# A change to a kernel

A Trainium2 kernel in raw Bass. Each change is traced through the code before it is run; then its result is given, and at the end why.

## The inputs

The reference program's inputs, by name, type and shape:

~~~text
x: float32 [4, 1024, 1024]
fside_BxSxS_0: float32 [4, 1024, 1024]
cond_512: float32 [4, 256]
L0_cond_w: float32 [1024]
L0_cond_u: float32 [1024]
L0_ffn_weight: float32 [1024, 1024]
L0_ffn_bias: float32 [1024]
~~~

## The kernel

This version passes the check below.

~~~python
from contextlib import ExitStack
import concourse.bass as bass
from concourse import mybir
from concourse.alu_op_type import AluOpType as ALU
P = 128
F32 = mybir.dt.float32
F16 = mybir.dt.float16
BF16 = mybir.dt.bfloat16
ACT = mybir.ActivationFunctionType
AX = mybir.AxisListType
E30 = 10686474581524.463
CAP = 30.0
DEN_MIN = 1e-8
LN_BIAS = 2.0 ** -60
S_MIN = 2.0 ** -40
HI_SCALE = 2.0 ** -4
LO_GAIN = 2.0 ** 14
SIGN = 0.5
TINY = 2.0 ** -126
TINY_GAIN = 2.0 ** 24
SEED = 2
def bi_wkv_binary_ffn(nc, x, k, cond, w, u, weight, bias, out):
    B, T, C = x.shape
    CT = C // P
    TT = T // P
    H = 512
    NH = T // H
    TH = H // P
    N = B * CT
    LAG = CT + 1
    TD = cond.shape[1]
    LAST = N - CT
    NO = 4
    SOON = N - 6
    NX = 3
    PLAIN = range(TT // 2 + 1, TT)
    assert T == C and NH == 2 and CT == 8 and N == 32
    MORE = {19: 23, 20: 25, 21: 28, 22: 30, 23: 32, 24: 32, 25: 36, 26: 39, 27: 42, 28: 45}
    def made(n):
        return 0 if n < LAG else 2 * LAST if n > N - 4 else MORE.get(n, 2 * (n - LAG + 1))
    CLEARED = {23: 32, 25: 35, 26: 38, 27: 41, 28: 44, 29: 47}
    def cleared(n):
        if n < LAG or n >= N - 2:
            return 0 if n < LAG else 2 * LAST
        return CLEARED.get(n, made(n) if made(n) == made(n - 1) else made(n) - 1)
    copied = {u - 1: n for n in range(N) for u in range(cleared(n - 1), cleared(n))}
    copied[2 * LAST - 1] = N - 2
    copied[4 * CT - 1] = LAST
    copied[4 * CT + 1] = LAST + 2
    added = []
    for m in range(LAST):
        n = copied[2 * m + 1] + 1
        while added.count(n) >= (2 if n >= N - 4 else 1) or added and n < added[-1]:
            n += 1
        added.append(n)
    assert added[-1] < N
    def summed(n):
        return [m for m in range(LAST) if added[m] == n]
    def tile_of(a, n):
        return a.rearrange("b (q p) (c f) -> b c p q f", p=P, f=P)[n // CT, n % CT]
    with ExitStack() as ctx:
        def sb(name, shape, dt=F32):
            return ctx.enter_context(nc.sbuf_tensor(name, shape, dt))
        def ps(name, shape, dt=F32):
            return ctx.enter_context(nc.psum_tensor(name, shape, dt))
        def sem(name):
            return ctx.enter_context(nc.semaphore(name))
        k_nat = [sb(f"k_nat{p}", [P, TT, P]) for p in range(2)]
        x_nat = [sb(f"x_nat{p}", [P, TT, P]) for p in range(NX)]
        pair = [sb(f"pair{p}", [P, 2, T]) for p in range(2)]
        ek = [a[:, 0, :] for a in pair]
        ekv = [a[:, 1, :] for a in pair]
        euk = [sb(f"euk{p}", [P, T]) for p in range(2)]
        own = [sb(f"own{p}", [P, T]) for p in range(2)]
        rec = [sb(f"rec{p}", [P, T]) for p in range(2)]
        wkv = [sb(f"wkv{p}", [P, T]) for p in range(2)]
        y_fm = [sb(f"y_fm{p}", [P, T]) for p in range(2)]
        o_nat = [sb(f"o_nat{p}", [P, TT, P]) for p in range(NO)]
        x_end = sb("x_end", [P, TT - 2, C])
        orow = sb("orow", [P, C])
        y_start = sb("y_start", [P, 2])
        acts = sb("acts", [P, 2, 2 * CT, T], F16)
        sgn = sb("sgn", [P, CT, C], F16)
        w_nat = y_fm
        junk = o_nat[2][:, :, :].rearrange("p q f -> p (q f)")
        park = [acts[:, 0, i, :].bitcast(F32) for i in range(CT)]
        s_nat = [o_nat[p][:, 0:TT // 2, :].rearrange("p q f -> p (q f)").bitcast(F16) for p in range(2)]
        ident = sb("ident", [P, P])
        ident16 = sb("ident16", [P, P], F16)
        rows = sb("rows", [3 * CT, P])
        wub = sb("wub", [P, 3 * CT])
        cond4 = sb("cond4", [B, TD])
        csum = sb("csum", [B, 1])
        ecs = sb("ecs", [P, B])
        tf1 = sb("tf1", [P, B])
        tf = sb("tf", [P, B])
        half = sb("half", [P, B])
        gain = sb("gain", [P, B])
        ew = sb("ew", [P, CT])
        eew = sb("eew", [P, CT])
        dec = sb("dec", [P, N])
        onem = sb("onem", [P, N])
        scl = sb("scl", [P, N])
        back = sb("back", [P, N])
        ucol = sb("ucol", [P, N])
        bcol = sb("bcol", [P, N])
        asum = sb("asum", [P, CT])
        oscale = sb("oscale", [P, N])
        lnb = sb("lnb", [P, 1])
        two = sb("two", [P, 1])
        tiny = sb("tiny", [P, 1])
        cap = sb("cap", [P, 1])
        lscl = sb("lscl", [P, N])
        iscl = sb("iscl", [P, N])
        capped = sb("capped", [P, N])
        kT = ps("kT", [P, T])
        sT = ps("sT", [P, T])
        prod = ps("prod", [P, NH, H])
        yT = ps("yT", [P, TH, P])
        cols = ps("cols", [P, H])
        cols_ps = cols[:, 0:2 * N].rearrange("p (a n) -> p a n", a=2)
        dec_ps, back_ps = cols_ps[:, 0, :], cols_ps[:, 1, :]
        wT = prod[:, 0, :].bitcast(F16).rearrange("p (c f) -> p c f", c=CT)
        wub_ps = yT[:, :, :].rearrange("p q f -> p (q f)")[:, 0:3 * CT]
        csum_ps = prod[:, 1, 0:B]
        s_par, s_cond, s_id, s_rows, s_wub, s_csum, s_every, s_ew, s_eew, s_ecs, s_const, s_ucol, s_dve, s_osc, s_gain = (
            sem(a) for a in ("s_par", "s_cond", "s_id", "s_rows", "s_wub", "s_csum", "s_every", "s_ew", "s_eew", "s_ecs",
                             "s_const", "s_ucol", "s_dve", "s_osc", "s_gain"))
        k_in, w_in, num_in = ([sem(f"{a}{p}") for p in range(2)] for a in ("k_in", "w_in", "num_in"))
        x_in = [sem(f"x_in{p}") for p in range(NX)]
        k_first = [sem(f"k_first{i}") for i in range(NH)]
        s_head, s_scl, s_lscl, s_capped = (sem(a) for a in ("s_head", "s_scl", "s_lscl", "s_capped"))
        o_out = [sem(f"o_out{p}") for p in range(NO)]
        x_out = [sem(f"x_out{b}") for b in range(B - 1)]
        t_in = {j: sem(f"t_in{j}") for j in PLAIN}
        t_out = [sem(f"t_out{q}") for q in range(TT)]
        b_in = [sem(f"b_in{q}") for q in range(TT)]
        s_tail, s_plain, s_soon = sem("s_tail"), sem("s_plain"), sem("s_soon")
        st = {a: sem("d_" + a) for a in (
            "kT", "below", "expE", "expU", "sig", "sT", "clamp", "val", "own", "Fd", "Fn", "starts", "yd", "yn", "den",
            "ln", "rec", "chk", "two", "inv", "gate", "base", "hi", "hib", "lo",
            "prod", "ev", "yT", "yc", "abs", "sgn", "wT", "wTc", "orow", "orow_sb", "early", "early_sb", "soon", "nat", "weighed", "joined", "scaled", "whole",
            "res", "prior_hi", "prior_hib", "prior_lo", "last_den", "last_ln", "last_rec", "last_chk", "last_inv", "last_gate",
            "last_base", "last_hi", "last_hib", "last_lo")}
        def seed(eng, *steps):
            for a in steps:
                eng.sem_inc(st[a], SEED)
        def done(eng, a, n):
            eng.wait_ge(st[a], n + 1 + SEED)
        def k_landed(eng, n):
            eng.wait_ge(k_in[n % 2], (n - 1 if n % 2 else n - 2) * 8 + 16)
        def landed(eng, sems, n, p):
            eng.wait_ge(sems[p], (n - p) * 8 + 16)
        def x_landed(eng, n):
            eng.wait_ge(x_in[n % NX], n // NX * 16 + 16)
        def flags(n):
            return dict(wt=int(n < CT), nxt=int(n + 1 < N), nxt3=int(n + 3 < N),
                        mid=int(1 <= n), low=int(2 <= n), late=int(LAG <= n))
        def run(step):
            for n in range(N):
                step(n, n % 2, **flags(n))
        yT_flat = yT[:, :, :].rearrange("p q f -> p (q f)")
        bank = [kT[:, 0:H], kT[:, H:T], prod[:, 0, :], yT_flat, prod[:, 1, :], cols[:, :], sT[:, H:T], sT[:, 0:H]]
        park_bank = [prod[:, 0, :], prod[:, 1, :], prod[:, 0, :], yT_flat, prod[:, 1, :], prod[:, 0, :], yT_flat,
                     prod[:, 1, :]]
        def made_in(u):
            return yT_flat if u == 4 * CT else prod[:, u % 2, :]
        def time_half(i):
            return slice(H, T) if i == 0 else slice(0, H)
        def x_of(n):
            return x_end[:, n - SOON, :].rearrange("p (q f) -> p q f", q=TT) if n >= SOON else x_nat[n % NX][:, :, :]
        def o_tail(j):
            if 3 <= j < TT - 2:
                return x_end[:, j - 3, :]
            if j == TT - 1:
                return x_end[:, 3, :]
            a = x_nat[(j + 2) % NX] if j < 3 else k_nat[0]
            return a[:, :, :].rearrange("p q f -> p (q f)")
        def rows_of(j):
            q = (j + TT // 2) % TT
            return slice(q * P, (q + 1) * P)
        def natural(a, j):
            return a[B - 1, rows_of(j), :]
        block = ctx.enter_context(nc.Block())
        @block.sync
        def _(sp):
            for i, a in enumerate((w, u, bias)):
                sp.dma_start(rows[i * CT:(i + 1) * CT, :], a.rearrange("(c p) -> c p", p=P)).then_inc(s_par, 16)
            sp.dma_start(cond4[:, :], cond).then_inc(s_cond, 16)
            sp.wait_ge(s_par, 48)
            sp.wait_ge(s_cond, 16)
            sp.dma_start(k_nat[1][:, :, :], tile_of(k, 1)).then_inc(k_in[1], 16)
            def load_x(n):
                sp.dma_start(x_nat[n % NX][:, :, :], tile_of(x, n)).then_inc(x_in[n % NX], 16)
            def load_tail(j):
                sp.wait_ge(b_in[j], 16)
                sp.dma_start(o_tail(j), natural(out, j)).then_inc(t_in[j], 16)
            def fill(b, q):
                t = slice(q * P, (q + 1) * P)
                sp.dma_start(out[b, t, :], x[b, t, :]).then_inc(x_out[b], 16)
            def fill_last(j):
                sp.dma_start(natural(out, j), natural(x, j)).then_inc(t_out[j], 16)
            load_x(0)
            load_x(1)
            def step(n, p, wt, nxt, nxt3, mid, low, late):
                if wt:
                    done(sp, "sgn", n - 2)
                    done(sp, "abs", n - 2)
                    sp.dma_start(w_nat[p][:, :], weight.rearrange("(o p) i -> o p i", p=P)[n])\
                      .then_inc(w_in[p], 16)
                if n == 0:
                    load_x(2)
                if nxt3:
                    done(sp, "kT", n + 1)
                    sp.dma_start(k_nat[1 - p][:, :, :], tile_of(k, n + 3)).then_inc(k_in[1 - p], 16)
                if mid and n + 2 < SOON:
                    done(sp, "sT", n - 1)
                    load_x(n + 2)
                if 4 <= n < 10:
                    sp.dma_start(x_of(SOON + n - 4), tile_of(x, SOON + n - 4)).then_inc(s_soon, 16)
                if n == N - 2:
                    done(sp, "sT", N - 4)
                    load_tail(5)
                    done(sp, "kT", N - 2)
                    load_tail(6)
                if n == N - 1:
                    done(sp, "sT", N - 3)
                    load_tail(7)
                if 1 <= n <= 3 * TT:
                    fill((n - 1) // TT, (n - 1) % TT)
                if 1 <= n <= TT:
                    fill_last(n - 1)
            run(step)
            for j in PLAIN:
                for h in range(NH):
                    done(sp, "res", 2 * j + h)
                    if j == TT - 1:
                        sp.dma_start(natural(out, j)[:, h * H:(h + 1) * H], o_tail(j)[:, h * H:(h + 1) * H])\
                          .then_inc(s_plain, 16)
                if j < TT - 1:
                    sp.dma_start(natural(out, j), o_tail(j)).then_inc(s_plain, 16)
            sp.wait_ge(s_plain, 16 * len(PLAIN) + 16)
            for p in range(NO):
                sp.wait_ge(o_out[p], 16 * len(range(p, LAST, NO)))
            sp.wait_ge(s_tail, 16 * (TT - len(PLAIN)))
        @block.gpsimd
        def _(pool):
            seed(pool, "chk", "inv", "base", "lo")
            pool.memset(ident[:, :], 1.0).then_inc(s_id, 1)
            pool.wait_ge(s_id, 1)
            pool.affine_select(out=ident[:, :], in_=ident[:, :], compare_op=ALU.is_equal, fill=0.0, base=0,
                               pattern=[[-1, P]], channel_multiplier=1).then_inc(s_id, 1)
            def low_half(n, p):
                done(pool, "hib", n)
                pool.tensor_tensor(acts[:, 1, n % (2 * CT), :], wkv[p][:, :], rec[p][:, :], ALU.subtract)\
                    .then_inc(st["lo"], 1)
            def biases(j):
                pool.wait_ge(t_out[j], 16)
                pool.dma_start(natural(out, j), bias.unsqueeze(0).to_broadcast([P, C]), accum_op=ALU.add)\
                    .then_inc(b_in[j], 16)
            def store(m):
                done(pool, "yc", 2 * m + 1)
                pool.wait_ge(x_out[m // CT], 16 * TT)
                pool.dma_start(tile_of(out, m), o_nat[m % NO][:, :, :], accum_op=ALU.add)\
                    .then_inc(o_out[m % NO], 16)
            def step(n, p, wt, nxt, nxt3, mid, low, late):
                W, R = wkv[1 - p][:, :], rec[1 - p][:, :]
                if mid:
                    done(pool, "yn", n - 1)
                    pool.dma_start(ekv[1 - p], own[1 - p][:, :], accum_op=ALU.add).then_inc(num_in[1 - p], 16)
                if 3 <= n < TT + 3:
                    biases(n - 3)
                ready = summed(n)
                if ready:
                    done(pool, "val", n)
                    store(ready[0])
                if mid:
                    done(pool, "rec", n - 1)
                    done(pool, "lo", n - 3)
                    pool.tensor_tensor(W, euk[1 - p][:, :], R, ALU.mult).then_inc(st["chk"], 1)
                for m in ready[1:]:
                    store(m)
                first = n % CT == 1 or n == N - 1
                if low and first:
                    low_half(n - 2, p)
                if mid:
                    done(pool, "two", n - 1)
                    pool.tensor_tensor(W, W, R, ALU.mult).then_inc(st["inv"], 1)
                if low and not first:
                    low_half(n - 2, p)
                if n == N - 1:
                    done(pool, "yn", n)
                    pool.dma_start(ekv[p], own[p][:, :], accum_op=ALU.add).then_inc(num_in[p], 16)
                if mid:
                    done(pool, "gate", n - 1)
                    landed(pool, num_in, n - 1, 1 - p)
                    pool.tensor_tensor(W, W, ekv[1 - p], ALU.mult).then_inc(st["base"], 1)
            run(step)
            def join(i):
                j, o = TT // 2 + i // 2, slice(i % 2 * H, (i % 2 + 1) * H)
                pool.tensor_tensor(park[i], park[i], orow[:, o], ALU.mult).then_inc(st["weighed"], 1)
                pool.wait_ge(st["weighed"], i - 1)
                pool.wait_ge(t_in[j], 16)
                pool.tensor_tensor(o_tail(j)[:, o], o_tail(j)[:, o], park[i], ALU.add).then_inc(st["joined"], 1)
            pool.wait_ge(st["last_base"], 2)
            pool.wait_ge(st["orow_sb"], 1)
            pool.wait_ge(st["early_sb"], CT)
            join(2)
            for j in range(TT - len(PLAIN)):
                join(3 + j)
                done(pool, "res", 2 * j + 1)
                pool.wait_ge(b_in[j], 16)
                pool.dma_start(natural(out, j), o_tail(j), accum_op=ALU.add).then_inc(s_tail, 16)
        @block.tensor
        def _(pe):
            seed(pe, "kT", "sT", "prod", "yT", "wT")
            def turn(dst, src, what, one):
                for q in range(src):
                    ins = pe.transpose(dst(q), what(q), one)
                return ins
            def k_turn(n, p):
                k_landed(pe, n)
                done(pe, "own", n - 1)
                turn(lambda q: kT[:, q * P:(q + 1) * P], TT, lambda q: k_nat[p][:, q, :],
                     ident[:, :]).then_inc(st["kT"], 1)
            def s_turn(n):
                if n < SOON:
                    done(pe, "sig", n)
                else:
                    pe.wait_ge(st["soon"], n - SOON + 1)
                done(pe, "gate", n - 1)
                turn(lambda q: sT[:, q * P:(q + 1) * P], TT, lambda q: x_of(n)[:, q, :],
                     ident[:, :]).then_inc(st["sT"], 1)
            def product(u, tiles):
                m, h = u // 2, u % 2
                for c in tiles:
                    for part, view in enumerate((sgn[:, :, :], sgn[:, :, :].bitcast(BF16))):
                        ins = pe.matmul(made_in(u), view[:, c, m % CT * P:m % CT * P + P],
                                        acts[:, part, m // CT % 2 * CT + c, h * H:(h + 1) * H],
                                        start=(part == 0 and c == 0), stop=(part == 1 and c == CT - 1))
                return ins
            def part(u, lo, hi):
                done(pe, "lo", u // (2 * CT) * CT + hi - 1)
                product(u, range(lo, hi))
            def rest(u):
                done(pe, "lo", u // (2 * CT) * CT + CT - 1)
                product(u, range(CT - 1, CT)).then_inc(st["prod"], 1)
            def unit(u):
                done(pe, "lo", u // (2 * CT) * CT + CT - 1)
                done(pe, "ev", u - 2)
                product(u, range(CT)).then_inc(st["prod"], 1)
            def turned(u):
                if 0 <= u < 2 * LAST:
                    done(pe, "ev", u)
                    done(pe, "yc", u - 1)
                    turn(lambda q: yT[:, q, :], TH,
                         lambda q: y_fm[u // 2 % 2][:, u % 2 * H + q * P:u % 2 * H + (q + 1) * P],
                         ident[:, :]).then_inc(st["yT"], 1)
            def begun(i):
                done(pe, "lo", N - 6)
                across(TT + i, park_bank[i], range(CT - 5), True, False)
                done(pe, "lo", N - 5)
                across(TT + i, park_bank[i], range(CT - 5, CT - 4), False, True).then_inc(st["early"], 1)
            def across(v, dst, tiles, begin, end):
                for c in tiles:
                    for part, view in enumerate((sgn[:, :, :], sgn[:, :, :].bitcast(BF16))):
                        ins = pe.matmul(dst, acts[:, part, LAST // CT % 2 * CT + c, rows_of(v // 2)],
                                        view[:, c, v % 2 * H:(v % 2 + 1) * H],
                                        start=(begin and part == 0 and c == tiles[0]),
                                        stop=(end and part == 1 and c == tiles[-1]))
                return ins
            pe.wait_ge(s_id, 2)
            pe.wait_ge(s_par, 48)
            pe.transpose(wub_ps, rows[:, :], ident[0:3 * CT, 0:3 * CT]).then_inc(s_rows, 1)
            pe.wait_ge(s_csum, 1)
            pe.matmul(csum_ps, csum[:, 0:1].to_broadcast([B, P]), ident[0:B, 0:B], start=True, stop=True)\
              .then_inc(s_every, 1)
            for i in range(NH):
                pe.wait_ge(k_first[i], 16)
                for q in range(i * TH, (i + 1) * TH):
                    ins = pe.transpose(kT[:, q * P:(q + 1) * P], k_nat[0][:, q, :], ident[:, :])
                ins.then_inc(s_head if i == 0 else st["kT"], 1)
            def step(n, p, wt, nxt, nxt3, mid, low, late):
                if n >= N - 2:
                    s_turn(n - 1)
                if n == N - 2:
                    done(pe, "ev", 2 * LAST - 2)
                    begun(0)
                    k_turn(n + 1, 1 - p)
                    turned(2 * LAST - 1)
                    begun(1)
                    pe.wait_ge(st["early_sb"], 1)
                    begun(2)
                    done(pe, "yc", 2 * LAST - 1)
                    begun(3)
                    pe.wait_ge(st["early_sb"], 2)
                    begun(4)
                    pe.wait_ge(st["early_sb"], 3)
                    begun(5)
                if n == N - 1:
                    pe.wait_ge(st["early_sb"], 4)
                    begun(6)
                    pe.wait_ge(st["early_sb"], 5)
                    begun(7)
                if n >= N - 2:
                    return
                units = list(range(made(n - 1), made(n)))
                sooner = N - 6 <= n
                if sooner:
                    s_turn(n - 1)
                first = n % CT == 1 and n >= LAG
                ahead = n == LAST
                split = units[0:3 if n == LAST + 1 else 2] if first else ()
                if first and n != LAST + 1:
                    done(pe, "ev", units[0] - 2)
                    part(units[0], 0, CT - 1)
                elif units and not first:
                    unit(units[0])
                if mid and not sooner:
                    s_turn(n - 1)
                if ahead:
                    turned(made(n) - 1)
                    for u in (made(n) + 1, made(n) + 2):
                        part(u, 0, CT - 2)
                if nxt:
                    k_turn(n + 1, 1 - p)
                if ahead:
                    done(pe, "yc", made(n) - 1)
                    part(made(n), 0, CT - 2)
                    for u in range(made(n), made(n) + 3):
                        part(u, CT - 2, CT - 1)
                if first and n != LAST + 1:
                    done(pe, "ev", units[1] - 2)
                    part(units[1], 0, CT - 1)
                if first:
                    rest(units[0])
                if n == LAST + 1:
                    rest(units[1])
                    rest(units[2])
                    turned(units[0])
                    unit(units[3])
                    turned(units[1])
                    units = ()
                if n == LAST + 2:
                    turned(units[0] - 2)
                for u in units[0:1]:
                    turned(u - 1)
                for u in units[1:]:
                    if u in split:
                        rest(u)
                    else:
                        unit(u)
                    turned(u - 1)
                if wt:
                    done(pe, "sgn", n)
                    done(pe, "wTc", n - 1)
                    turn(lambda c: wT[:, c, :], CT, lambda c: s_nat[p][:, c * P:(c + 1) * P],
                         ident16[:, :]).then_inc(st["wT"], 1)
                if not wt and not late:
                    done(pe, "wTc", CT - 1)
                    pe.wait_ge(s_osc, 1)
                    turn(lambda c: prod[:, c // TH, c % TH * P:(c % TH + 1) * P], CT,
                         lambda c: oscale[:, LAST + c:LAST + c + 1].to_broadcast([P, P]),
                         ident[:, :]).then_inc(st["orow"], 1)
                    pe.wait_ge(st["orow_sb"], 1)
            run(step)
            done(pe, "own", N - 1)
            done(pe, "lo", N - 4)
            for v in (0, 1):
                across(v, bank[v], range(CT - 3), True, False)
            pe.wait_ge(st["early_sb"], 6)
            across(2, bank[2], range(CT - 3), True, False)
            pe.wait_ge(st["early_sb"], 7)
            across(3, bank[3], range(CT - 3), True, False)
            s_turn(N - 1)
            pe.wait_ge(st["early_sb"], 8)
            across(4, bank[4], range(CT - 3), True, False)
            done(pe, "lo", N - 3)
            for v in range(5):
                across(v, bank[v], range(CT - 3, CT - 2), False, False)
            done(pe, "yd", N - 1)
            across(5, bank[5], range(CT - 2), True, False)
            pe.wait_ge(st["last_gate"], 1)
            across(6, bank[6], range(CT - 2), True, False)
            def ended(v, lo):
                across(v, bank[v % TT], range(lo, CT), v >= TT, True).then_inc(st["nat"], 1)
            pe.wait_ge(st["prior_lo"], 1)
            pe.wait_ge(st["last_lo"], 1)
            for v in range(5):
                ended(v, CT - 2)
            pe.wait_ge(st["last_gate"], 2)
            across(7, bank[7], range(CT - 2), True, False)
            for v in range(5, TT):
                ended(v, CT - 2)
            pe.wait_ge(st["prior_lo"], 2)
            pe.wait_ge(st["last_lo"], 2)
            for v in range(TT, 2 * TT):
                done(pe, "res", v - TT)
                ended(v, CT - 4)
        @block.scalar
        def _(act):
            seed(act, "below", "expE", "expU", "sig", "ln", "rec", "two", "hi", "hib", "ev", "yc", "abs", "sgn", "wTc")
            for i in range(NH):
                act.dma_start(k_nat[0][:, i * TH:(i + 1) * TH, :], tile_of(k, 0)[:, i * TH:(i + 1) * TH, :])\
                   .then_inc(k_first[i], 16)
            act.preload_act_table_set("natural_log_exp_and_others")
            act.wait_ge(s_wub, 1)
            act.activation(ew[:, :], wub[:, 0:CT], ACT.Exp).then_inc(s_ew, 1)
            act.wait_ge(s_ew, 1)
            act.activation(eew[:, :], ew[:, :], ACT.Exp, scale=-1.0).then_inc(s_eew, 1)
            act.wait_ge(s_every, 1)
            act.activation(ecs[:, :], csum_ps, ACT.Exp, scale=-1.0).then_inc(s_ecs, 1)
            def exps(n, p):
                done(act, "kT", n)
                done(act, "den", n - 2)
                act.activation(ek[p], kT[:, :], ACT.Relu, scale=-1.0, bias=cap[:, 0:1]).then_inc(st["below"], 1)
                act.wait_ge(s_capped, 1)
                done(act, "below", n - 1)
                act.activation(ek[p], ek[p], ACT.Exp, scale=-1.0, bias=capped[:, n:n + 1]).then_inc(st["expE"], 1)
                act.activation(euk[p][:, :], kT[:, :], ACT.Exp, bias=ucol[:, n:n + 1])\
                   .then_inc(st["expU"], 1)
            def evac(u):
                m, h = u // 2, u % 2
                act.wait_ge(s_osc, 1)
                done(act, "prod", u)
                if u >= 4:
                    done(act, "yT", u - 4)
                act.activation(y_fm[m % 2][:, h * H:(h + 1) * H], made_in(u), ACT.Identity,
                               scale=oscale[:, m:m + 1], bias=bcol[:, m:m + 1]).then_inc(st["ev"], 1)
            def y_copy(u):
                m, h = u // 2, u % 2
                if h == 0 and m >= NO:
                    act.wait_ge(o_out[m % NO], m // NO * 16)
                done(act, "yT", u)
                act.copy(o_nat[m % NO][:, h * TH:(h + 1) * TH, :], yT[:, :, :]).then_inc(st["yc"], 1)
            def clear(lo, hi):
                for u in range(lo, hi):
                    evac(u)
                    if u >= 1:
                        y_copy(u - 1)
            def inverse(n, p):
                done(act, "den", n)
                done(act, "lo", n - 2)
                act.activation(rec[p][:, :], euk[p][:, :], ACT.Ln, bias=lnb[:, 0:1]).then_inc(st["ln"], 1)
                done(act, "ln", n)
                act.activation(rec[p][:, :], rec[p][:, :], ACT.Exp, scale=-1.0).then_inc(st["rec"], 1)
            def halves(n, p):
                if n >= 2 * CT:
                    done(act, "prod", n // CT * 2 * CT - 2 * CT - 1)
                high = acts[:, 0, n % (2 * CT), :]
                act.mul(high, wkv[p][:, :], 1.0 / LO_GAIN).then_inc(st["hi"], 1)
                done(act, "hi", n)
                act.mul(rec[p][:, :], high, LO_GAIN).then_inc(st["hib"], 1)
            def early_out(i):
                act.wait_ge(st["early"], i + 1)
                act.copy(park[i], park_bank[i]).then_inc(st["early_sb"], 1)
            act.wait_ge(s_const, 5)
            act.wait_ge(s_ucol, 2)
            act.wait_ge(s_head, 1)
            act.activation(ek[0][:, 0:H], kT[:, 0:H], ACT.Exp)
            done(act, "kT", 0)
            act.activation(ek[0][:, H:T], kT[:, H:T], ACT.Exp).then_inc(st["expE"], 1)
            act.activation(euk[0][:, :], kT[:, :], ACT.Exp, bias=ucol[:, 0:1]).then_inc(st["expU"], 1)
            act.dma_start(k_nat[0][:, :, :], tile_of(k, 2)).then_inc(k_in[0], 16)
            act.wait_ge(s_scl, 1)
            act.activation(lscl[:, :], scl[:, :], ACT.Ln).then_inc(s_lscl, 1)
            act.wait_ge(s_lscl, 1)
            act.activation(iscl[:, :], lscl[:, :], ACT.Exp, scale=-1.0).then_inc(s_lscl, 1)
            def step(n, p, wt, nxt, nxt3, mid, low, late):
                if mid:
                    inverse(n - 1, 1 - p)
                if n == LAST + 2:
                    y_copy(4 * CT + 1)
                if n == N - 2:
                    clear(cleared(n - 1), cleared(n))
                if n == N - 1:
                    early_out(4)
                    early_out(5)
                if low:
                    done(act, "base", n - 2)
                    halves(n - 2, p)
                sooner = cleared(n - 1) if n == LAST + 2 else min(made(n - 1), cleared(n - 1) + 1)
                if not wt and not late:
                    done(act, "abs", CT - 1)
                    act.wait_ge(s_gain, 1)
                    for b in range(B):
                        ins = act.activation(oscale[:, b * CT:(b + 1) * CT], asum[:, :], ACT.Identity,
                                             scale=gain[:, b:b + 1])
                    ins.then_inc(s_osc, 1)
                if n == LAST:
                    y_copy(4 * CT - 1)
                if late and n < N - 2:
                    clear(cleared(n - 1), sooner)
                if mid:
                    done(act, "chk", n - 1)
                    act.activation(wkv[1 - p][:, :], wkv[1 - p][:, :], ACT.Identity,
                                   scale=-HI_SCALE * LO_GAIN, bias=two[:, 0:1]).then_inc(st["two"], 1)
                if n == N - 2:
                    early_out(0)
                    y_copy(2 * LAST - 1)
                if n == N - 1:
                    early_out(6)
                    early_out(7)
                if LAST + 1 < n < N - 2:
                    clear(sooner, min(sooner + 1, cleared(n)))
                    sooner += 1
                if nxt:
                    exps(n + 1, 1 - p)
                if n == N - 2:
                    for i in (1, 2, 3):
                        early_out(i)
                if late:
                    later = max(sooner, min(cleared(n), made(n - 1) + 1))
                    if n == LAST + 1:
                        evac(4 * CT)
                        evac(4 * CT + 1)
                        y_copy(4 * CT)
                        evac(4 * CT + 2)
                    elif n < N - 2:
                        clear(sooner, later)
                if wt:
                    landed(act, w_in, n, p)
                    done(act, "abs", n - 1)
                    act.activation(junk, w_nat[p][:, :], ACT.Abs, accum_out=asum[:, n:n + 1])\
                       .then_inc(st["abs"], 1)
                    done(act, "wT", n - 2)
                    act.activation(s_nat[p], w_nat[p][:, :], ACT.Sign, scale=TINY_GAIN, bias=tiny[:, 0:1])\
                       .then_inc(st["sgn"], 1)
                if p == 0 and n < SOON:
                    for i in range(2):
                        x_landed(act, n + i)
                        act.activation(x_of(n + i), x_of(n + i), ACT.Sigmoid).then_inc(st["sig"], 1)
                    act.preload_act_table_set("natural_log_exp_and_others")
                if n in (11, 13, 15):
                    for i in range(n - 11, n - 9):
                        act.wait_ge(s_soon, 16 * (N - SOON))
                        act.activation(x_of(SOON + i), x_of(SOON + i), ACT.Sigmoid).then_inc(st["soon"], 1)
                    act.preload_act_table_set("natural_log_exp_and_others")
                if wt:
                    done(act, "wT", n)
                    act.mul(sgn[:, :, n * P:(n + 1) * P], wT, SIGN).then_inc(st["wTc"], 1)
                if not wt and not late:
                    act.wait_ge(st["orow"], 1)
                    act.copy(orow[:, 0:H], prod[:, 0, :])
                    act.copy(orow[:, H:C], prod[:, 1, :]).then_inc(st["orow_sb"], 1)
                if late and n < N - 2 and n != LAST + 1:
                    clear(later, cleared(n))
            run(step)
            def last_inverse(i):
                t = time_half(i)
                act.wait_ge(st["last_den"], i + 1)
                act.activation(rec[1][:, t], euk[1][:, t], ACT.Ln, bias=lnb[:, 0:1]).then_inc(st["last_ln"], 1)
                act.wait_ge(st["last_ln"], i + 1)
                act.activation(rec[1][:, t], rec[1][:, t], ACT.Exp, scale=-1.0).then_inc(st["last_rec"], 1)
            def last_halves(i):
                t = time_half(i)
                high = acts[:, 0, (N - 1) % (2 * CT), t]
                act.wait_ge(st["last_base"], i + 1)
                act.mul(high, wkv[1][:, t], 1.0 / LO_GAIN).then_inc(st["last_hi"], 1)
                act.wait_ge(st["last_hi"], i + 1)
                act.mul(rec[1][:, t], high, LO_GAIN).then_inc(st["last_hib"], 1)
            def prior_halves(i):
                t = time_half(i)
                high = acts[:, 0, (N - 2) % (2 * CT), t]
                done(act, "base", N - 2)
                act.mul(high, wkv[0][:, t], 1.0 / LO_GAIN).then_inc(st["prior_hi"], 1)
                act.wait_ge(st["prior_hi"], i + 1)
                act.mul(rec[0][:, t], high, LO_GAIN).then_inc(st["prior_hib"], 1)
            done(act, "lo", N - 3)
            last_inverse(0)
            prior_halves(0)
            last_inverse(1)
            last_halves(0)
            prior_halves(1)
            last_halves(1)
        @block.vector
        def _(dve):
            seed(dve, "clamp", "val", "own", "Fd", "Fn", "starts", "yd", "yn", "den", "gate", "res")
            c = [0]
            def link(ins):
                c[0] += 1
                ins.then_inc(s_dve, 1)
                dve.wait_ge(s_dve, c[0])
            def per_batch(col):
                return col.unsqueeze(1).to_broadcast([P, B, CT])
            dve.wait_ge(s_id, 2)
            dve.tensor_copy(ident16[:, :], ident[:, :]).then_inc(s_const, 1)
            dve.memset(lnb[:, :], LN_BIAS).then_inc(s_const, 1)
            dve.memset(two[:, :], 2.0 * HI_SCALE * LO_GAIN).then_inc(s_const, 1)
            dve.memset(tiny[:, :], TINY).then_inc(s_const, 1)
            dve.memset(cap[:, :], CAP).then_inc(s_const, 1)
            dve.wait_ge(s_cond, 16)
            dve.tensor_reduce(csum[:, :], cond4[:, :], AX.X, ALU.add).then_inc(s_csum, 1)
            dve.wait_ge(s_rows, 1)
            dve.tensor_copy(wub[:, :], wub_ps).then_inc(s_wub, 1)
            dve.wait_ge(s_wub, 1)
            dve.tensor_copy(ucol[:, :].rearrange("p (b c) -> p b c", b=B), per_batch(wub[:, CT:2 * CT]))\
               .then_inc(s_ucol, 1)
            dve.tensor_copy(bcol[:, :].rearrange("p (b c) -> p b c", b=B), per_batch(wub[:, 2 * CT:3 * CT]))\
               .then_inc(s_ucol, 1)
            dve.wait_ge(s_ecs, 1)
            link(dve.tensor_scalar(tf1[:, :], ecs[:, :], 1.0, None, ALU.add))
            link(dve.reciprocal(tf[:, :], tf1[:, :]))
            link(dve.tensor_scalar(half[:, :], tf[:, :], 0.5, 0.5, ALU.mult, ALU.add))
            dve.wait_ge(s_eew, 1)
            link(dve.tensor_tensor(dec[:, :].rearrange("p (b c) -> p b c", b=B), per_batch(eew[:, :]),
                                   half[:, :].unsqueeze(2).to_broadcast([P, B, CT]), ALU.mult))
            link(dve.tensor_scalar(onem[:, :], dec[:, :], -1.0, 1.0, ALU.mult, ALU.add))
            link(dve.scalar_tensor_tensor(scl[:, :], dec[:, :], 1.0, onem[:, :], ALU.add, ALU.mult))
            dve.tensor_scalar(scl[:, :], scl[:, :], S_MIN, None, ALU.max).then_inc(s_scl, 1)
            dve.wait_ge(s_scl, 1)
            link(dve.tensor_copy(dec_ps, dec[:, :]))
            link(dve.reciprocal(back[:, :], scl[:, :]))
            def shares():
                link(dve.tensor_tensor(back_ps, back[:, :], dec[:, :], ALU.mult))
                dve.tensor_scalar(gain[:, :], tf[:, :], 0.2 / HI_SCALE / (C * SIGN), 0.8 / HI_SCALE / (C * SIGN),
                                  ALU.mult, ALU.add).then_inc(s_gain, 1)
            def caps():
                dve.wait_ge(s_lscl, 2)
                link(dve.tensor_tensor(iscl[:, :], iscl[:, :], scl[:, :], ALU.mult))
                dve.scalar_tensor_tensor(capped[:, :], iscl[:, :], CAP - 1.0, lscl[:, :], ALU.add, ALU.add)\
                   .then_inc(s_capped, 1)
            def forward(buf, n, kind):
                d = dec_ps[:, n:n + 1].to_broadcast([P, T])
                dve.tensor_tensor_scan(buf, d, buf, 0.0, ALU.mult, ALU.add).then_inc(st["F" + kind], 1)
            def starts(n, p):
                done(dve, "Fd", n)
                done(dve, "Fn", n)
                dve.tensor_tensor(y_start[:, :].unsqueeze(2), pair[p][:, :, T - 1:T],
                                  back_ps[:, n:n + 1].unsqueeze(1).to_broadcast([P, 2, 1]), ALU.mult)\
                   .then_inc(st["starts"], 1)
            def backward(buf, n, kind):
                d = dec_ps[:, n:n + 1].to_broadcast([P, T])
                i = 0 if kind == "d" else 1
                done(dve, "starts", n)
                dve.tensor_tensor_scan(buf[:, ::-1], d, buf[:, ::-1], y_start[:, i:i + 1], ALU.mult, ALU.add)\
                   .then_inc(st["y" + kind], 1)
            def step(n, p, wt, nxt, nxt3, mid, low, late):
                m = n - LAG
                E, V, U, W = ek[p], ekv[p], euk[p][:, :], wkv[1 - p][:, :]
                done(dve, "expE", n)
                if n == 0:
                    dve.tensor_scalar(E, E, E30, scl[:, 0:1], ALU.min, ALU.mult).then_inc(st["clamp"], 1)
                    shares()
                    done(dve, "clamp", 0)
                done(dve, "base", n - 2)
                done(dve, "expU", n)
                dve.tensor_tensor(V, E, kT[:, :], ALU.mult).then_inc(st["val"], 1)
                dve.scalar_tensor_tensor(own[p][:, :], U, E30, kT[:, :], ALU.min, ALU.mult)\
                   .then_inc(st["own"], 1)
                if n == 0:
                    caps()
                forward(E, n, "d")
                done(dve, "val", n)
                forward(V, n, "n")
                starts(n, p)
                backward(V, n, "n")
                if mid:
                    done(dve, "inv", n - 1)
                    done(dve, "sT", n - 1)
                    dve.scalar_tensor_tensor(W, W, HI_SCALE * LO_GAIN / DEN_MIN, sT[:, :], ALU.min, ALU.mult)\
                       .then_inc(st["gate"], 1)
                backward(E, n, "d")
                done(dve, "yd", n)
                if n < N - 1:
                    dve.scalar_tensor_tensor(U, U, E30, E, ALU.min, ALU.add).then_inc(st["den"], 1)
            run(step)
            S = HI_SCALE * LO_GAIN
            def last_den(i):
                t = time_half(i)
                dve.scalar_tensor_tensor(euk[1][:, t], euk[1][:, t], E30, ek[1][:, t], ALU.min, ALU.add)\
                   .then_inc(st["last_den"], 1)
            def last_refine(i):
                t = time_half(i)
                W, R = wkv[1][:, t], rec[1][:, t]
                dve.wait_ge(st["last_rec"], i + 1)
                dve.scalar_tensor_tensor(W, euk[1][:, t], -S, R, ALU.mult, ALU.mult).then_inc(st["last_chk"], 1)
                dve.wait_ge(st["last_chk"], i + 1)
                dve.scalar_tensor_tensor(W, W, 2.0 * S, R, ALU.add, ALU.mult).then_inc(st["last_inv"], 1)
            def last_gate(i):
                t = time_half(i)
                W = wkv[1][:, t]
                dve.wait_ge(st["last_inv"], i + 1)
                done(dve, "sT", N - 1)
                dve.scalar_tensor_tensor(W, W, S / DEN_MIN, sT[:, t], ALU.min, ALU.mult).then_inc(st["last_gate"], 1)
                dve.wait_ge(st["last_gate"], i + 1)
                landed(dve, num_in, N - 1, 1)
                dve.tensor_tensor(W, W, ekv[1][:, t], ALU.mult).then_inc(st["last_base"], 1)
            def prior_lo(i):
                t = time_half(i)
                dve.wait_ge(st["prior_hib"], i + 1)
                dve.tensor_tensor(acts[:, 1, (N - 2) % (2 * CT), t], wkv[0][:, t], rec[0][:, t], ALU.subtract)\
                   .then_inc(st["prior_lo"], 1)
            def last_lo(i):
                t = time_half(i)
                dve.wait_ge(st["last_hib"], i + 1)
                dve.tensor_tensor(acts[:, 1, (N - 1) % (2 * CT), t], wkv[1][:, t], rec[1][:, t], ALU.subtract)\
                   .then_inc(st["last_lo"], 1)
            last_den(0)
            last_den(1)
            last_refine(0)
            last_gate(0)
            prior_lo(0)
            last_refine(1)
            last_lo(0)
            last_gate(1)
            for v in range(2 * TT):
                o = slice(v % 2 * H, (v % 2 + 1) * H)
                dve.wait_ge(st["nat"], v + 1)
                dve.wait_ge(st["orow_sb"], 1)
                if v // 2 in PLAIN:
                    dve.tensor_tensor(bank[v % TT], bank[v % TT], orow[:, o], ALU.mult).then_inc(st["scaled"], 1)
                    dve.wait_ge(st["scaled"], v - 2 * PLAIN[0] + 1)
                    dve.wait_ge(st["joined"], v - 2 * PLAIN[0] + 1)
                    dve.tensor_tensor(o_tail(v // 2)[:, o], bank[v % TT], o_tail(v // 2)[:, o], ALU.add)\
                       .then_inc(st["res"], 1)
                    continue
                if v >= TT:
                    dve.wait_ge(st["early_sb"], CT)
                    dve.tensor_tensor(bank[v % TT], bank[v % TT], park[v - TT], ALU.add).then_inc(st["whole"], 1)
                    dve.wait_ge(st["whole"], v - TT + 1)
                dve.tensor_tensor(o_tail(v // 2)[:, o], bank[v % TT], orow[:, o], ALU.mult).then_inc(st["res"], 1)
                if v == 0:
                    prior_lo(1)
                    last_lo(1)
_INS = ["x", "fside_BxSxS_0", "cond_512", "L0_cond_w", "L0_cond_u", "L0_ffn_weight", "L0_ffn_bias"]
_OUTS = [((4, 1024, 1024), "float32")]
def kernel(**inputs):
    import numpy as _np
    import concourse.bacc as _bacc
    from concourse import mybir as _mybir
    from concourse.bass_utils import run_bass_kernel_spmd as _run
    nc = _bacc.Bacc("TRN2", target_bir_lowering=False, num_devices=1)
    arrays, args = {}, []
    for name in _INS:
        a = _np.ascontiguousarray(inputs[name])
        arrays[f"in_{name}_dram"] = a
        args.append(nc.dram_tensor(f"in_{name}_dram", a.shape, _mybir.dt.from_np(a.dtype), kind="ExternalInput").ap())
    for i, (shape, dtype) in enumerate(_OUTS):
        dt = _mybir.dt.from_np(_np.dtype(dtype))
        args.append(nc.dram_tensor(f"out_{i}_dram", shape, dt, kind="ExternalOutput").ap())
    bi_wkv_binary_ffn(nc, *args)
    r = _run(nc, [arrays], core_ids=[0])
    return r.results[0]["out_0_dram"]
~~~

## The check

Each version is built for the chip and then run in the instruction-level simulator with its race detector on. The run must end, and the outputs must be finite and agree with the reference within bounds. A version can fail by a data race, a semaphore race, a deadlock, NaN or inf, wrong values, a read of memory that it has not written, or a refusal by the build. The simulator fills memory that was never written with NaN and refuses most reads of bytes that still belong to an earlier tile.

## Change 1, to the kernel above

~~~diff
--- before.py
+++ after.py
@@ -33,6 +33,7 @@
     NO = 4
     SOON = N - 6
     NX = 3
+    NV = 3
     PLAIN = range(TT // 2 + 1, TT)
     assert T == C and NH == 2 and CT == 8 and N == 32
     MORE = {19: 23, 20: 25, 21: 28, 22: 30, 23: 32, 24: 32, 25: 36, 26: 39, 27: 42, 28: 45}
@@ -67,9 +68,9 @@
             return ctx.enter_context(nc.semaphore(name))
         k_nat = [sb(f"k_nat{p}", [P, TT, P]) for p in range(2)]
         x_nat = [sb(f"x_nat{p}", [P, TT, P]) for p in range(NX)]
-        pair = [sb(f"pair{p}", [P, 2, T]) for p in range(2)]
-        ek = [a[:, 0, :] for a in pair]
-        ekv = [a[:, 1, :] for a in pair]
+        terms = sb("terms", [P, 2 + NV, T])
+        ek = [terms[:, p, :] for p in range(2)]
+        ekv = [terms[:, 2 + p, :] for p in range(NV)]
         euk = [sb(f"euk{p}", [P, T]) for p in range(2)]
         own = [sb(f"own{p}", [P, T]) for p in range(2)]
         rec = [sb(f"rec{p}", [P, T]) for p in range(2)]
@@ -87,9 +88,9 @@
         s_nat = [o_nat[p][:, 0:TT // 2, :].rearrange("p q f -> p (q f)").bitcast(F16) for p in range(2)]
         ident = sb("ident", [P, P])
         ident16 = sb("ident16", [P, P], F16)
-        rows = sb("rows", [3 * CT, P])
+        rows = x_end[0:3 * CT, 0, 0:P]
         wub = sb("wub", [P, 3 * CT])
-        cond4 = sb("cond4", [B, TD])
+        cond4 = x_end[0:B, 1, 0:TD]
         csum = sb("csum", [B, 1])
         ecs = sb("ecs", [P, B])
         tf1 = sb("tf1", [P, B])
@@ -185,8 +186,8 @@
         @block.sync
         def _(sp):
             for i, a in enumerate((w, u, bias)):
-                sp.dma_start(rows[i * CT:(i + 1) * CT, :], a.rearrange("(c p) -> c p", p=P)).then_inc(s_par, 16)
-            sp.dma_start(cond4[:, :], cond).then_inc(s_cond, 16)
+                sp.dma_start(x_end[i * CT:(i + 1) * CT, 0, 0:P], a.rearrange("(c p) -> c p", p=P)).then_inc(s_par, 16)
+            sp.dma_start(cond4, cond).then_inc(s_cond, 16)
             sp.wait_ge(s_par, 48)
             sp.wait_ge(s_cond, 16)
             sp.dma_start(k_nat[1][:, :, :], tile_of(k, 1)).then_inc(k_in[1], 16)
@@ -263,38 +264,31 @@
                 pool.wait_ge(x_out[m // CT], 16 * TT)
                 pool.dma_start(tile_of(out, m), o_nat[m % NO][:, :, :], accum_op=ALU.add)\
                     .then_inc(o_out[m % NO], 16)
+            def base(n):
+                done(pool, "gate", n)
+                landed(pool, num_in, n, n % 2)
+                pool.tensor_tensor(wkv[n % 2][:, :], wkv[n % 2][:, :], ekv[n % NV], ALU.mult).then_inc(st["base"], 1)
             def step(n, p, wt, nxt, nxt3, mid, low, late):
                 W, R = wkv[1 - p][:, :], rec[1 - p][:, :]
-                if mid:
-                    done(pool, "yn", n - 1)
-                    pool.dma_start(ekv[1 - p], own[1 - p][:, :], accum_op=ALU.add).then_inc(num_in[1 - p], 16)
+                if low:
+                    base(n - 2)
                 if 3 <= n < TT + 3:
                     biases(n - 3)
-                ready = summed(n)
-                if ready:
-                    done(pool, "val", n)
-                    store(ready[0])
                 if mid:
                     done(pool, "rec", n - 1)
                     done(pool, "lo", n - 3)
                     pool.tensor_tensor(W, euk[1 - p][:, :], R, ALU.mult).then_inc(st["chk"], 1)
-                for m in ready[1:]:
-                    store(m)
-                first = n % CT == 1 or n == N - 1
-                if low and first:
+                if low:
                     low_half(n - 2, p)
                 if mid:
                     done(pool, "two", n - 1)
                     pool.tensor_tensor(W, W, R, ALU.mult).then_inc(st["inv"], 1)
-                if low and not first:
-                    low_half(n - 2, p)
+                done(pool, "yn", n)
+                pool.dma_start(ekv[n % NV], own[p][:, :], accum_op=ALU.add).then_inc(num_in[p], 16)
                 if n == N - 1:
-                    done(pool, "yn", n)
-                    pool.dma_start(ekv[p], own[p][:, :], accum_op=ALU.add).then_inc(num_in[p], 16)
-                if mid:
-                    done(pool, "gate", n - 1)
-                    landed(pool, num_in, n - 1, 1 - p)
-                    pool.tensor_tensor(W, W, ekv[1 - p], ALU.mult).then_inc(st["base"], 1)
+                    base(n - 1)
+                for m in summed(n):
+                    store(m)
             run(step)
             def join(i):
                 j, o = TT // 2 + i // 2, slice(i % 2 * H, (i % 2 + 1) * H)
@@ -371,7 +365,7 @@
                 return ins
             pe.wait_ge(s_id, 2)
             pe.wait_ge(s_par, 48)
-            pe.transpose(wub_ps, rows[:, :], ident[0:3 * CT, 0:3 * CT]).then_inc(s_rows, 1)
+            pe.transpose(wub_ps, rows, ident[0:3 * CT, 0:3 * CT]).then_inc(s_rows, 1)
             pe.wait_ge(s_csum, 1)
             pe.matmul(csum_ps, csum[:, 0:1].to_broadcast([B, P]), ident[0:B, 0:B], start=True, stop=True)\
               .then_inc(s_every, 1)
@@ -576,9 +570,6 @@
                 if n == N - 1:
                     early_out(4)
                     early_out(5)
-                if low:
-                    done(act, "base", n - 2)
-                    halves(n - 2, p)
                 sooner = cleared(n - 1) if n == LAST + 2 else min(made(n - 1), cleared(n - 1) + 1)
                 if not wt and not late:
                     done(act, "abs", CT - 1)
@@ -591,6 +582,9 @@
                     y_copy(4 * CT - 1)
                 if late and n < N - 2:
                     clear(cleared(n - 1), sooner)
+                if low:
+                    done(act, "base", n - 2)
+                    halves(n - 2, p)
                 if mid:
                     done(act, "chk", n - 1)
                     act.activation(wkv[1 - p][:, :], wkv[1 - p][:, :], ACT.Identity,
@@ -690,7 +684,7 @@
             dve.memset(tiny[:, :], TINY).then_inc(s_const, 1)
             dve.memset(cap[:, :], CAP).then_inc(s_const, 1)
             dve.wait_ge(s_cond, 16)
-            dve.tensor_reduce(csum[:, :], cond4[:, :], AX.X, ALU.add).then_inc(s_csum, 1)
+            dve.tensor_reduce(csum[:, :], cond4, AX.X, ALU.add).then_inc(s_csum, 1)
             dve.wait_ge(s_rows, 1)
             dve.tensor_copy(wub[:, :], wub_ps).then_inc(s_wub, 1)
             dve.wait_ge(s_wub, 1)
@@ -726,7 +720,7 @@
             def starts(n, p):
                 done(dve, "Fd", n)
                 done(dve, "Fn", n)
-                dve.tensor_tensor(y_start[:, :].unsqueeze(2), pair[p][:, :, T - 1:T],
+                dve.tensor_tensor(y_start[:, :].unsqueeze(2), terms[:, p:3 + n % NV:2 + n % NV - p, T - 1:T],
                                   back_ps[:, n:n + 1].unsqueeze(1).to_broadcast([P, 2, 1]), ALU.mult)\
                    .then_inc(st["starts"], 1)
             def backward(buf, n, kind):
@@ -737,13 +731,13 @@
                    .then_inc(st["y" + kind], 1)
             def step(n, p, wt, nxt, nxt3, mid, low, late):
                 m = n - LAG
-                E, V, U, W = ek[p], ekv[p], euk[p][:, :], wkv[1 - p][:, :]
+                E, V, U, W = ek[p], ekv[n % NV], euk[p][:, :], wkv[1 - p][:, :]
                 done(dve, "expE", n)
                 if n == 0:
                     dve.tensor_scalar(E, E, E30, scl[:, 0:1], ALU.min, ALU.mult).then_inc(st["clamp"], 1)
                     shares()
                     done(dve, "clamp", 0)
-                done(dve, "base", n - 2)
+                done(dve, "base", n - NV)
                 done(dve, "expU", n)
                 dve.tensor_tensor(V, E, kT[:, :], ALU.mult).then_inc(st["val"], 1)
                 dve.scalar_tensor_tensor(own[p][:, :], U, E30, kT[:, :], ALU.min, ALU.mult)\
@@ -754,16 +748,20 @@
                 done(dve, "val", n)
                 forward(V, n, "n")
                 starts(n, p)
-                backward(V, n, "n")
-                if mid:
+                def gate():
                     done(dve, "inv", n - 1)
                     done(dve, "sT", n - 1)
                     dve.scalar_tensor_tensor(W, W, HI_SCALE * LO_GAIN / DEN_MIN, sT[:, :], ALU.min, ALU.mult)\
                        .then_inc(st["gate"], 1)
+                backward(V, n, "n")
+                if n == N - 1:
+                    gate()
                 backward(E, n, "d")
                 done(dve, "yd", n)
                 if n < N - 1:
                     dve.scalar_tensor_tensor(U, U, E30, E, ALU.min, ALU.add).then_inc(st["den"], 1)
+                    if mid:
+                        gate()
             run(step)
             S = HI_SCALE * LO_GAIN
             def last_den(i):
@@ -785,7 +783,7 @@
                 dve.scalar_tensor_tensor(W, W, S / DEN_MIN, sT[:, t], ALU.min, ALU.mult).then_inc(st["last_gate"], 1)
                 dve.wait_ge(st["last_gate"], i + 1)
                 landed(dve, num_in, N - 1, 1)
-                dve.tensor_tensor(W, W, ekv[1][:, t], ALU.mult).then_inc(st["last_base"], 1)
+                dve.tensor_tensor(W, W, ekv[(N - 1) % NV][:, t], ALU.mult).then_inc(st["last_base"], 1)
             def prior_lo(i):
                 t = time_half(i)
                 dve.wait_ge(st["prior_hib"], i + 1)
~~~

### Trace

1. Hunks in order.
- `NV = 3` is added.
- `pair` becomes `terms` [128, 5, 1024], with `ek` at indices 0 and 1 and `ekv` at 2, 3 and 4.
- `rows` and `cond4` become views of `x_end`, and their DMAs, transpose and reduce follow.
- Pool: `base(n-2)` opens step n, the numerator DMA for n moves into step n, `low_half` goes before `inv`, and stores go last without `val`.
- ACT: `halves(n-2)` moves after the early `clear`.
- DVE: `starts` takes a strided slice of `terms`. `V` is `ekv[n % NV]`. The wait becomes `done(dve, "base", n - NV)`. The gate moves to the end of the step, except at N-1.
- `last_gate` reads `ekv[(N - 1) % NV]`.

2. Space, in bytes per partition. `k_nat` 8192, `x_nat` 12288, `terms` 20480, the five pairs `euk own rec wkv y_fm` 40960, `o_nat` 16384, `x_end` 24576, `orow` 4096, `acts` 65536 and `sgn` 16384 give 208896. The identities and `wub` add 864. The small columns and `y_start` add about 1484. The total is about 211244, or roughly 211500 if small tensors are padded to 32. The Trainium skill's SBUF page gives about 208 KiB usable, which is 212992. It fits.

3. Are the views of `x_end` overwritten early? `rows` is index 0, written under `s_par` and read by the PE transpose after `s_par` 48. `cond4` is index 1, read by DVE after `s_cond` 16. The first later write is sync's `x_of(SOON + n - 4)` at n=4, after `done(sp, "kT", 5)`. That PE increment follows the `wub_ps` transpose in PE order, and also follows `pe.wait_ge(s_csum, 1)`, which is the reduce. Both reads precede the overwrite.

4. The slice `p:3 + v:2 + v - p`, with v = n % 3. For p=0, v=0 it is 0:3:2, giving 0 and 2. For p=1, v=0 it is 1:3:1, giving 1 and 2. For p=1, v=2 it is 1:5:3, giving 1 and 4. There are always two entries, `ek[p]` then `ekv[v]`, matching `y_start` columns 0 and 1. At n=31, p=1 and v=1, so 1:4:2 gives 1 and 3, and `last_gate` uses `ekv[1]`, which is index 3. Consistent.

5. Can the new order deadlock? Middle trip n=12:
- Pool `base(10)` needs gate 10 (end of DVE step 11) and the DMA of 10 (Pool step 10).
- `chk(11)` needs rec 11 from ACT step 12, which needs den 11 (DVE step 11) and lo 9 (Pool step 11).
- ACT `halves(10)` needs base 10, already issued.
- `low_half(10)` needs hib 10.
- `two(11)` needs chk 11, and `inv(11)` needs two 11.
- DVE step 12 starts on base 9 from Pool step 11, and its gate 11 needs inv 11 and sT 11. PE's `s_turn(11)` in step 12 needs gate 10.

No link points forward.

6. Ends and the early `clear`. At n=0 Pool waits only `yn` 0. At n=27 the early clear is unit 38 plus `y_copy(37)`. PE makes 38 in step 26 and turns 37 straight after, needing only ev 37 and yc 36. At n=30, `evac(47)` and `y_copy(46)` rest on PE step 29. At n=31, gate 30 precedes the backward scan of E, `base(30)` runs after the last numerator DMA, and `prior_halves` waits base 30. ACT's `early_out(4)` and `early_out(5)` rest on PE step 30. No cycle appears.

7. Reuse of `ekv`. Slot n % 3 was last read by `base(n-3)`, and DVE waits that base before `val`. `base(n-3)` itself waits `num_in` for n-3, so the accumulating DMA into the slot has landed too. Closed.

8. Semaphore counts on `num_in`. In step n, `base(n-2)` waits `(n - 2 - p) * 8 + 16` on `num_in[p]` before DMA n increments it. At n=2 that is 16, after DMA 0 alone. One DMA is in flight per semaphore at each wait, so no count is filled by a different DMA.

9. Reuse of `own`. The reader is `pool.dma_start(ekv[n % NV], own[p][:, :], accum_op=ALU.add).then_inc(num_in[p], 16)`. The next writer of `own[p]` is DVE at n+2: `dve.scalar_tensor_tensor(own[p][:, :], U, E30, kT[:, :], ALU.min, ALU.mult)`. `own` still has two buffers, while `ekv` has three. What orders DVE's write at n after the DMA of n-2 has read? Before the change it was `done(dve, "base", n - 2)`, since base n-2 waits `num_in` for n-2. Now the wait is for base n-3, which concerns the other `own` buffer.

10. Other routes to that order, with n=2 and `own[0]`. DMA 0 is issued in Pool step 0 after yn 0. Its only completion signal is `num_in[0]`, waited on only in `base` (and by DVE at the very end for `num_in[1]`). `base(0)` is the first item of Pool step 2. DVE at step 2 has waited:
- base -1, met by the seed (`wait_ge(..., 2)`);
- expE 2 and expU 2, from ACT step 1, which rest on kT 2, den 0, chk 0 and `capped`;
- gate 0's inputs inv 0 and sT 0. Inv 0 is Pool step 1, after DMA 0 was issued but with no wait on its completion.

PE's `k_turn(2)` waits own 1 and a k load. None carries `num_in[0]` ≥ 16.

11. Does Pool order carry it? Pool step 1 instructions follow the issue of DMA 0, but issue is not completion. The Trainium skill's DMA page says that only the full completion count shows the data has landed, and that the issuing queue does not order it. So the read of `own[0]` by DMA 0 and DVE's write of `own[0]` at step 2 are unordered.

12. A middle trip, n=12: DMA 10 is issued in Pool step 10, and its landing is first awaited in `base(10)`, Pool step 12. DVE's `own` write in step 12 waits base 9 and work of Pool step 11. The pair is unordered again. DVE's gate n-1 in step n does descend from base n-2 through `halves` and `two`, but it comes after the `own` write.

13. Remaining places. `wkv` and `rec` reuse is closed by `done(pool, "lo", n - 3)` and by lo n-3 in `inverse`. `exps(n+1)` overwrites `euk` after `two(n-1)`, hence after chk n-1. `ek` reuse is closed by den n-1. Stores wait `yc` and `x_out`, so the lost `val` wait guarded no bytes.

14. Weighing. Space, slices, slots and the wait graph hold. The one fault is the two-deep `own`, whose only guard was the base n-2 wait. In time the DMA would probably finish well before the overwrite, so the values may be right, but no wait establishes it and a race detector should report it at DVE step 2. The forecast is a data race on `own`.

Verdict before the run: it fails with a data race (chance of passing: 10 in 100).

### Result

The version failed with a data race.

~~~text
RaceCondition: Single-core race (core 0)
WRITE(own0) without proper synchronization with prior op READ(own0) that updates num_in0 to 16, but this WRITE only waited on num_in0 >= 0. The prior op is SDMA packets on SWDGE queue 0 (qPoolDynamic) engines 0,1,2,3,4,5,6,7,8,9,10,11,12,13,14,15 (#0 on engine 0).
Prior Instruction I-263 :  PL DMACopy wait:S[d_yn]>=3 out=[dt.float32@terms_set+2048:[[5120, 128], [1, 1024]]] in=[dt.float32@own0_set:[[1024, 128], [1, 1024]]] queue=qPoolDynamic mode=Copy oob_is_err=True cce_op=AluOpType.add single_packet=False ant_dge_precooked=False  update:S[num_in0]+=16
Current Instruction I-4158 : DVE TensorScalarPtr out=[dt.float32@own0_set:[[1024, 128], [1, 1024]]] in=[dt.float32@euk0_set:[[1024, 128], [1, 1024]], 10686474581524.463, dt.float32@kT_set:[[1024, 128], [1, 1024]]] op0=AluOpType.min reverse0=False op1=AluOpType.mult reverse1=False apply_transpose=False is_tensor_scalar_addr=False is_scalar_tensor_tensor=True is_tensor_tensor_scan=False negate_second_output=False  update:S[d_own]++1
~~~

## Trying a fix

Steps 9 to 12 found it. Message: I-263, the DMA of item 0, reads `own0` and raises `num_in0` to 16; DVE's `own` write, I-4158, had waited only for 0. The loosened `n - NV` wait caused it. Repair: await item n-2's landing directly, for both buffers; a third 4096-byte `own` would not fit.

~~~diff
--- before.py
+++ after.py
@@ -741,4 +741,6 @@
                 done(dve, "expU", n)
                 dve.tensor_tensor(V, E, kT[:, :], ALU.mult).then_inc(st["val"], 1)
+                if low:
+                    landed(dve, num_in, n - 2, p)
                 dve.scalar_tensor_tensor(own[p][:, :], U, E30, kT[:, :], ALU.min, ALU.mult)\
                    .then_inc(st["own"], 1)
~~~

At n=2 DVE now waits for `num_in[0]` at 16, and at n=3 for `num_in[1]` at 16, so each read of `own` precedes its overwrite. The next increment follows `yn` n, hence this wait. From n=3, `base` n-3 already follows the issue of DMA n-2 in Pool order, so no cycle is added; DMA 0 needs only `yn` 0. No space is used. The remaining risk is a second race hidden behind the reordered steps or the shared `terms`. Chance of passing: 80 in 100.

The patched version passed the check.

The run confirms the cure: `own` is now overwritten only after DMA n-2 has landed. The patched version was not run on a chip. The wait adds the missing order and keeps the loosened `base` wait, but DVE's scans of item n stand behind the landing too. The old fault hid no other that this check reports. No run tested the shared views, the reordered stores or the later gate alone.

## Why change 1 failed

The message names the missing wait, and the Trainium skill's DMA page gives the deciding rule: the full semaphore count of a DMA shows that it has finished with its data, and the order of issue does not.

Before the change `done(dve, "base", n - 2)` stood before the `own` write. That `base` waits for the landing of DMA n-2, so DVE inherited it. DMA n is issued only after `yn` n, so it cannot fill the count of the new wait. A chip has the same unordered pair; whether the write would overtake the read there was not run.

The trace in hindsight. The forecast was right, and steps 9 to 11 decided it. Step 2's sum recounts to 211244 bytes, step 4's slices and step 8's thresholds hold, and n=12 in step 12 is consistent. Step 14's view that the values "may be right" is a guess about timing that no run shows. The pass of the patched version, with only this wait added, agrees with steps 2 to 8 and 13 on build, slices, slot reuse and wait graph, taken together.

To carry over. When one buffer of a pipeline is deepened and a wait is loosened to match, list every other buffer that this wait also protected, here the source of an accumulating DMA. Check that the next write to each is still ordered after its last use. Where that use is a DMA and the next writer is an engine, a wait for that DMA's full completion count gives the order, whether the writer waits itself or inherits the wait from another engine.
